# Start-up of the two-half GRU kernel (input and bias loads, order of the first products, fill counts before and during the scan) and its final step

A Trainium2 kernel in Tile, reviewed for correctness before it was run.

## The reference

~~~python
import numpy as np
import jax
import jax.numpy as jnp
def _softmax(x, axis=-1):
    return jax.nn.softmax(x, axis=axis)
def _gelu(x):
    return jax.nn.gelu(x, approximate=True)
def _silu(x):
    return jax.nn.silu(x)
def _sigmoid(x):
    return jax.nn.sigmoid(x)
def _layernorm(x, axis=-1, eps=1e-05):
    m = jnp.mean(x, axis=axis, keepdims=True)
    v = jnp.var(x, axis=axis, keepdims=True)
    return (x - m) / jnp.sqrt(v + eps)
def _scatter_add(tgt, idx, src, axis=0):
    return tgt.at[idx].add(src)
def _segment_sum(src, seg, n):
    return jax.ops.segment_sum(src, seg, n)
kernel_name = 'mk_cond_resid_d1_seqx_r2_fb1bed'
def setup_inputs(seed: int=0):
    np.random.seed(seed)
    _w = jnp.asarray
    def _rec_inputs():
        import jax
        import jax.numpy as jnp
        _rk = jax.random.key(seed)
        x = -0.000125 + 0.9999 * jax.random.normal(jax.random.fold_in(_rk, 1), (64, 128, 512), jnp.float32)
        _lenS = 128 - jax.random.randint(jax.random.fold_in(_rk, 7), (64,), 0, max(1, 128 // 4) + 1, jnp.int32)
        _lenS2 = 128 - jax.random.randint(jax.random.fold_in(_rk, 8), (64,), 0, max(1, 128 // 4) + 1, jnp.int32)
        cond_1024 = -0.00493535 + 1.00056 * jax.random.normal(jax.random.fold_in(_rk, 11), (64, 512), jnp.float32)
        return (x, cond_1024)
    x, cond_1024 = _rec_inputs()
    def _L0_cond_setup():
        import jax, jax.numpy as jnp
        import numpy as np
        INPUT_DIM = 512
        HIDDEN_DIM = 512
        CHUNK_SIZE = 4
        def _linear_params(key, fan_in, fan_out):
            kw, kb = jax.random.split(key)
            bound = 1.0 / np.sqrt(fan_in)
            W = jax.random.uniform(kw, (fan_in, fan_out), jnp.float32, -bound, bound)
            b = jax.random.uniform(kb, (fan_out,), jnp.float32, -bound, bound)
            return (W, b)
        def _gru_forward(x, h0, Wz, bz, Wr, br, Wh, bh, Wp, bp):
            B, T, D = x.shape
            t = jnp.arange(T)
            do_prop = ((t + 1) % CHUNK_SIZE == 0) & (t < T - 1)
            xs = jnp.transpose(x, (1, 0, 2))
            def step(h, inp):
                x_t, prop = inp
                comb = jnp.concatenate([x_t, h], axis=-1)
                z = jax.nn.sigmoid(comb @ Wz + bz)
                r = jax.nn.sigmoid(comb @ Wr + br)
                comb2 = jnp.concatenate([x_t, r * h], axis=-1)
                h_cand = jnp.tanh(comb2 @ Wh + bh)
                h_new = (1.0 - z) * h + z * h_cand
                h_next = jnp.where(prop, jnp.tanh(h_new @ Wp + bp), h_new)
                return (h_next, h_new)
            _, ys = jax.lax.scan(step, h0, (xs, do_prop))
            return jnp.transpose(ys, (1, 0, 2))
        key = jax.random.key(seed)
        ks = jax.random.split(key, 6)
        x = jax.random.normal(ks[0], (64, 256, INPUT_DIM), jnp.float32)
        h0 = jax.random.normal(ks[1], (64, HIDDEN_DIM), jnp.float32)
        Wz, bz = _linear_params(ks[2], INPUT_DIM + HIDDEN_DIM, HIDDEN_DIM)
        Wr, br = _linear_params(ks[3], INPUT_DIM + HIDDEN_DIM, HIDDEN_DIM)
        Wh, bh = _linear_params(ks[4], INPUT_DIM + HIDDEN_DIM, HIDDEN_DIM)
        Wp, bp = _linear_params(ks[5], HIDDEN_DIM, HIDDEN_DIM)
        return {'x': x, 'h0': h0, 'Wz': Wz, 'bz': bz, 'Wr': Wr, 'br': br, 'Wh': Wh, 'bh': bh, 'Wp': Wp, 'bp': bp}
    _L0_cond_all = _L0_cond_setup()
    _L0_cond_in = {k: v for k, v in _L0_cond_all.items() if k in ('Wz', 'bz', 'Wr', 'br', 'Wh', 'bh', 'Wp', 'bp')}
    del _L0_cond_all
    return {'x': x, 'cond_1024': cond_1024, 'L0_cond_Wz': _L0_cond_in['Wz'], 'L0_cond_bz': _L0_cond_in['bz'], 'L0_cond_Wr': _L0_cond_in['Wr'], 'L0_cond_br': _L0_cond_in['br'], 'L0_cond_Wh': _L0_cond_in['Wh'], 'L0_cond_bh': _L0_cond_in['bh'], 'L0_cond_Wp': _L0_cond_in['Wp'], 'L0_cond_bp': _L0_cond_in['bp']}
def reference(x, cond_1024, L0_cond_Wz, L0_cond_bz, L0_cond_Wr, L0_cond_br, L0_cond_Wh, L0_cond_bh, L0_cond_Wp, L0_cond_bp):
    import jax
    import jax.numpy as jnp
    def _L0_cond_ref(x, h0, Wz, bz, Wr, br, Wh, bh, Wp, bp):
        import jax, jax.numpy as jnp
        import numpy as np
        INPUT_DIM = 512
        HIDDEN_DIM = 512
        CHUNK_SIZE = 4
        def _linear_params(key, fan_in, fan_out):
            kw, kb = jax.random.split(key)
            bound = 1.0 / np.sqrt(fan_in)
            W = jax.random.uniform(kw, (fan_in, fan_out), jnp.float32, -bound, bound)
            b = jax.random.uniform(kb, (fan_out,), jnp.float32, -bound, bound)
            return (W, b)
        def _gru_forward(x, h0, Wz, bz, Wr, br, Wh, bh, Wp, bp):
            B, T, D = x.shape
            t = jnp.arange(T)
            do_prop = ((t + 1) % CHUNK_SIZE == 0) & (t < T - 1)
            xs = jnp.transpose(x, (1, 0, 2))
            def step(h, inp):
                x_t, prop = inp
                comb = jnp.concatenate([x_t, h], axis=-1)
                z = jax.nn.sigmoid(comb @ Wz + bz)
                r = jax.nn.sigmoid(comb @ Wr + br)
                comb2 = jnp.concatenate([x_t, r * h], axis=-1)
                h_cand = jnp.tanh(comb2 @ Wh + bh)
                h_new = (1.0 - z) * h + z * h_cand
                h_next = jnp.where(prop, jnp.tanh(h_new @ Wp + bp), h_new)
                return (h_next, h_new)
            _, ys = jax.lax.scan(step, h0, (xs, do_prop))
            return jnp.transpose(ys, (1, 0, 2))
        return _gru_forward(x, h0, Wz, bz, Wr, br, Wh, bh, Wp, bp)
    x = x + _L0_cond_ref(x, cond_1024, L0_cond_Wz, L0_cond_bz, L0_cond_Wr, L0_cond_br, L0_cond_Wh, L0_cond_bh, L0_cond_Wp, L0_cond_bp)
    return x
_drawn_inputs = setup_inputs
def setup_inputs(seed=0):
    import zlib
    import numpy as np
    out = dict(_drawn_inputs(seed))
    spreads = {}
    factors = {'L0_cond_bz': 28.431,
     'L0_cond_Wr': 23.515,
     'L0_cond_br': 64.0,
     'L0_cond_bh': 4.394,
     'L0_cond_bp': 7.723}
    for name, (base, spread) in spreads.items():
        noise = np.random.default_rng([zlib.crc32(name.encode()), seed]).standard_normal(out[name].shape)
        drawn = base * np.exp(spread * noise) if base else spread * noise
        out[name] = jnp.asarray(drawn.astype(out[name].dtype))
    for name, factor in factors.items():
        out[name] = (out[name] * factor).astype(out[name].dtype)
    return out
~~~

## The kernel before

This version passed the check below.

~~~python
from contextlib import ExitStack
import concourse.bass as bass
import concourse.tile as tile
from concourse import mybir
from concourse.bass import ts
from concourse.masks import make_identity
from concourse._compat import with_exitstack
F32 = mybir.dt.float32
BF16 = mybir.dt.bfloat16
U16 = mybir.dt.uint16
AF = mybir.ActivationFunctionType
ALU = mybir.AluOpType
PSUM = bass.MemoryType.PSUM
@with_exitstack
def kernel_body(
    ctx: ExitStack,
    tc: tile.TileContext,
    x: bass.AP,
    h0: bass.AP,
    Wz: bass.AP,
    bz: bass.AP,
    Wr: bass.AP,
    br: bass.AP,
    Wh: bass.AP,
    bh: bass.AP,
    Wp: bass.AP,
    bp: bass.AP,
    out: bass.AP,
):
    nc = tc.nc
    B, T, D = x.shape
    H = h0.shape[1]
    P = 128
    S = 2
    V = B // S
    NQ = P // V
    J = H // NQ
    C = 2
    K = D // P
    Q4 = 4
    CHUNK = 4
    FIRST = 2
    LAST = T // Q4 - 1
    R, Z, H_ = range(3)
    assert V * NQ == P and D == H and J == P and T % 8 == 0
    const = ctx.enter_context(tc.tile_pool(name="const", bufs=1))
    xrp = ctx.enter_context(tc.tile_pool(name="xr", bufs=2))
    one = ctx.enter_context(tc.tile_pool(name="one", bufs=1))
    xtp = ctx.enter_context(tc.tile_pool(name="xt", bufs=2))
    mbp = ctx.enter_context(tc.tile_pool(name="mb", bufs=3))
    two = ctx.enter_context(tc.tile_pool(name="two", bufs=2))
    ps_c = ctx.enter_context(tc.tile_pool(name="ps_c", bufs=1, space=PSUM))
    ctx.enter_context(tc.manual_schedule())
    zeros = one.tile([P, 4 * J], BF16, tag="cq", name="zeros")
    nc.vector.memset(zeros, 0.0)
    ones = const.tile([1, V], F32, name="ones")
    nc.gpsimd.memset(ones, 1.0)
    ident = const.tile([B, B], F32, name="ident")
    make_identity(nc, ident)
    wx = const.tile([P, K, 3, H], F32, name="wx")
    wh = [const.tile([P, K, H], F32, name=f"wh_{i}") for i in range(3)]
    wp = const.tile([P, K, H], F32, name="wp")
    tw_all = const.tile([P, 3, S * NQ * 3 * J // 2], F32, name="tw")
    tw = {
        n: tw_all[:, n - 2].rearrange("p (a q g u) -> p a q g u", a=S, q=NQ, g=3) for n in (2, 3, 4)
    }
    d5 = const.tile([P, S, NQ, 3, J // 2], F32, name="d5")
    din = const.tile([P, 3, NQ, 3, J // 4], F32, name="din")
    tt = const.tile([P, 7, 3, NQ, 3, J // 4], F32, name="tt")
    gates_in = (Wr, Wz, Wh)
    bias_row = tw_all.rearrange("p a b -> p (a b)")[0:1, : 3 * H].rearrange("p (i n) -> p i n", i=3)
    def part(q):
        return slice(q * V, (q + 1) * V)
    def load_x(tile_, t0, n, j=0, engs=(nc.sync, nc.sync)):
        for h in range(S):
            for q in (0, 2, 1, 3):
                engs[q // 2].dma_start(
                    out=tile_[part(q), j : j + n, h, :], in_=x[ts(h, V), t0 : t0 + n, ts(q, J)]
                )
    def load_w(wt, w, k0=0, k1=K, engs=(nc.sync, nc.sync)):
        for q in (0, 2, 1, 3):
            engs[q // 2].dma_start(
                out=wt[part(q), k0:k1, :],
                in_=w[q * P + k0 * V : q * P + k1 * V, :].rearrange("(k e) n -> e k n", e=V),
            )
    both_queues = (nc.sync, nc.scalar)
    xr = {}
    def new_xr(g):
        xr[g] = xrp.tile([P, Q4, S, J], F32, tag="xr", name=f"xr_{g}")
    def load_step(t, engs=both_queues):
        for q in (0, 2, 1, 3):
            engs[q // 2].dma_start(
                out=xr[0][part(q), t], in_=x[:, t, ts(q, J)].rearrange("(h b) u -> b h u", h=S)
            )
    def load_wx(i, k0, k1):
        nc.sync.dma_start(
            out=wx[:, k0:k1, i, :],
            in_=gates_in[i][:D].rearrange("(p k) n -> p k n", k=K)[:, k0:k1],
        )
    h_init = two.tile([P, S, J], F32, tag="h", name="h_init")
    bias_x = const.tile([P, C, S, 3, J // 2], F32, name="bias_x")
    bias_p = const.tile([P, S, J], F32, name="bias_p")
    new_xr(0)
    x_rows = one.tile([P, Q4, S, J], F32, tag="xs0", name="x_rows")[:B].rearrange(
        "b t h u -> b (t h u)"
    )
    for t in range(2):
        both_queues[t].dma_start(out=x_rows[:, ts(t, D)], in_=x[:, t, :])
    for k0 in (0, 2):
        load_wx(R, k0, k0 + 2)
    for i, b in enumerate((br, bh, bz)):
        nc.gpsimd.dma_start(out=bias_row[:, i, :], in_=b.rearrange("(o n) -> o n", o=1))
    dummy = const.tile([1, 1], F32, name="dummy")
    nc.scalar.activation(dummy, ones[:, 0:1], AF.Sigmoid)
    for i in (Z, H_):
        load_wx(i, 0, K)
    load_step(2, (nc.sync, nc.sync))
    held = const.tile([1, 1], F32, name="held")
    nc.gpsimd.tensor_copy(held, wx[0:1, 2, R, 0:1])
    for h in range(S):
        nc.gpsimd.dma_start(
            out=h_init[:, h, :],
            in_=h0[ts(h, V), :].rearrange("b (q j) -> q b j", q=NQ),
        )
    def load_wh(i):
        load_w(wh[i], gates_in[i][D:], engs=both_queues)
    xs = {}
    def load_xs(g):
        if g * Q4 < T:
            xs[g] = one.tile([P, Q4, S, J], F32, tag=f"xs{g % 2}", name=f"xs_{g}")
            load_x(xs[g], g * Q4, Q4)
    def later_loads():
        new_xr(1)
        load_x(xr[1], Q4, Q4)
        for t in range(2):
            for h in range(S):
                nc.sync.dma_start(
                    out=xr[0][:, t, h, :], in_=x[ts(h, V), t, :].rearrange("b (q u) -> q b u", q=NQ)
                )
        load_xs(2)
        load_w(wp, Wp)
        for q in range(NQ):
            nc.sync.dma_start(
                out=bias_p[part(q)],
                in_=bp.rearrange("(o d c j) -> c o d j", o=1, d=2, c=2)[q % 2].broadcast_to(
                    [V, S, J]
                ),
            )
    P_ = 3
    rec = [ps_c.tile([P, 2, 2, J], F32, name=f"rec_{n}") for n in ("0", "1", "z")]
    z = rec[2][:, 1]
    def gate_ps(i, h):
        return rec[2][:, 0] if i == Z else rec[h][:, 0 if i == R else 1]
    scratch = [ps_c.tile([P, 4 * J], F32, name=f"scratch_{n}") for n in "qraxy"]
    q_ps, r_ps, a_ps, *x_two = (
        s[:, : 3 * J].rearrange("p (m h v) -> p m h v", m=2, h=S) for s in scratch
    )
    q_bank, r_bank, a_bank, *x_banks = range(5)
    r_ = scratch[r_bank][:, 3 * J :]
    def quarters(v):
        return v.rearrange("p n (d c j) -> p c n d j", d=2, c=2)
    def spread(bank, rows, which):
        bank = bank.rearrange("p (i d j) -> p i d j", i=2, d=2)
        for h in range(S):
            for c in range(2):
                nc.tensor.matmul(
                    bank[part(2 * h + c), 0 : len(which)],
                    lhsT=ones,
                    rhs=quarters(bias_row[:, rows])[:, c],
                    start=True,
                    stop=True,
                )
        for j, i in enumerate(which):
            nc.scalar.copy(
                bias_x[:, :, :, i, :].rearrange("p n d u -> p d n u"),
                bank[:, j].rearrange("p d (n u) -> p d n u", n=C),
            )
    bias0 = bias_x[:, 0]
    bias_d = const.tile([P, S, 3, J // 2], F32, name="bias_d")
    def idle(n):
        for i in range(n):
            nc.tensor.matmul(
                rec[i // NQ % 3].rearrange("p a d n -> p (a d n)")[part(i % NQ)],
                lhsT=zeros[:, :V],
                rhs=zeros,
                start=True,
                stop=True,
            )
    def products(ps, h, left, rhs, start=False):
        for c in range(2):
            nc.tensor.matmul(
                ps[part(2 * h + c)],
                lhsT=left,
                rhs=rhs(c),
                start=start,
                stop=True,
                skip_group_check=True,
            )
    def gate(i, h, lT, w):
        for k in range(K):
            products(gate_ps(i, h), h, lT[:, h, ts(k, V)], lambda c: quarters(w)[:, c, k])
            yield S * J
    def product(ps, h, lT, w, k, start=False):
        c0, s0 = divmod(k, C)
        products(
            ps.rearrange("p (d j) -> p d j", d=2),
            h,
            lT[:, c0, s0 * B + h * V : s0 * B + (h + 1) * V],
            lambda c: quarters(w)[:, c, k],
            start,
        )
    def crossed(dst, h, i, func):
        for d in range(2):
            nc.scalar.activation(dst[ts(d, 2 * V)], gate_ps(i, h)[ts(h, 2 * V), d, :], func)
    def turn(dst, src):
        nc.vector.transpose(out=dst, in_=src)
    def new_T(tag, name):
        return two.tile([P, S, P], F32, tag=tag, name=name)
    xT = {}
    def join_x(g, i):
        if g * Q4 >= T:
            return
        if g not in xT:
            xT[g] = xtp.tile([P, Q4, C, P], F32, tag="xT", name=f"xT_{g}")
        src = xr[g] if g < FIRST else xs[g]
        nc.vector.transpose(
            out=xT[g][:, i].rearrange("p c (a h b) -> p h (c a) b", a=S, h=S),
            in_=src[:, i].rearrange("p h (e k) -> p h k e", k=K),
        )
    def turn_rows(t, bank):
        if 0 not in xT:
            xT[0] = xtp.tile([P, Q4, C, P], F32, tag="xT", name="xT_0")
        for k in range(K):
            nc.tensor.transpose(
                bank[:, ts(k, B)],
                x_rows[:, ts(t, D)].rearrange("b (p k) -> b k p", k=K)[:, k],
                ident,
            )
        nc.vector.tensor_copy(xT[0][:, t].rearrange("p c n -> p (c n)"), bank[:, : K * B])
    def outer(kb, nb, ka):
        return wx[:, kb * S + ka, :, :].rearrange("p g (q n u) -> p n q g u", q=NQ, n=C)[:, nb]
    OPERAND = {
        1: lambda ka: outer(0, 0, ka),
        2: lambda ka: outer(1, 0, ka),
        3: lambda ka: outer(1, 1, ka),
        4: lambda ka: tw[4][:, ka],
        5: lambda ka: d5[:, ka],
        6: lambda ka: tw[2][:, ka],
        7: lambda ka: tw[3][:, ka],
    }
    def inner(i, ka, na):
        return OPERAND[i](ka)[:, :, :, ts(na, J // 4)]
    def leftover(i):
        return din[:, i - 1] if i <= 3 else inner(i, 0, 1)
    def factor(i, j):
        return {
            1: lambda: inner(i, 0, 0),
            2: lambda: inner(i, 1, 0),
            3: lambda: inner(i, 1, 1),
            4: lambda: tt[:, i - 1, 2],
            5: lambda: leftover(i),
            6: lambda: tt[:, i - 1, 0],
            7: lambda: tt[:, i - 1, 1],
        }[j]()
    def sum_outer(n):
        for ka in range(S):
            if n == 3:
                nc.gpsimd.tensor_sub(tw[3][:, ka], outer(1, 1, ka), outer(0, 1, ka))
            elif n == 2:
                nc.gpsimd.tensor_add(tw[2][:, ka], tw[3][:, ka], outer(0, 0, ka))
            else:
                nc.gpsimd.tensor_sub(tw[4][:, ka], outer(1, 0, ka), tw[2][:, ka])
    def sum_outer_1(eng):
        for ka in range(S):
            eng.tensor_sub(d5[:, ka], outer(0, 1, ka), outer(0, 0, ka))
    def sum_inner(i, eng, gates=slice(0, 3)):
        def of(v):
            return v[:, :, gates]
        t = [of(tt[:, i - 1, n]) for n in range(3)]
        v = {ab: of(inner(i, *ab)) for ab in ((0, 0), (0, 1), (1, 0), (1, 1))}
        eng.tensor_sub(t[1], v[1, 1], v[0, 1])
        eng.tensor_add(t[0], t[1], v[0, 0])
        eng.tensor_sub(t[2], v[1, 0], t[0])
        eng.tensor_sub(of(leftover(i)), v[0, 1], v[0, 0])
    sx = {}
    def four(dst, top, low):
        half = B
        left, right = (lambda v: v[..., :half]), (lambda v: v[..., half:])
        nc.gpsimd.tensor_add(dst[0], left(low), right(low))
        nc.gpsimd.tensor_sub(dst[1], dst[0], left(top))
        nc.gpsimd.tensor_sub(dst[2], left(top), left(low))
        nc.gpsimd.tensor_sub(dst[3], right(top), dst[1])
    def sum_raw12(g):
        v = xT[g]
        sx[g, 12] = one.tile([P, 4, C, B], F32, tag="s12r", name=f"s12r_{g}")
        four([sx[g, 12][:, n] for n in range(4)], v[:, 0], v[:, 1])
    def sum_raw34(g):
        v = xT[g]
        sx[g, 34] = one.tile([P, 4, C, B], F32, tag="s73", name=f"s34r_{g}")
        four([sx[g, 34][:, n] for n in range(4)], v[:, 2], v[:, 3])
    def sum_raw4(g):
        v = xT[g]
        sx[g, 4] = one.tile([P, 4, B], F32, tag="s4r", name=f"s4r_{g}")
        four([sx[g, 4][:, n] for n in range(4)], v[:, 2, 1], v[:, 3, 1])
    def sum_s12(g):
        v = xT[g]
        o = sx[g, "o12"] = one.tile([P, 2, 2, P], F32, tag="o12", name=f"o12_{g}")
        nc.gpsimd.tensor_add(o[:, 0], v[:, 2:4, 0, :], v[:, 2:4, 1, :])
        nc.gpsimd.tensor_sub(o[:, 1], o[:, 0], v[:, 0:2, 0, :])
        s = sx[g, 56] = one.tile([P, 4, 2, B], F32, tag="s56", name=f"s56_{g}")
        four([s[:, n] for n in range(4)], o[:, :, 0], o[:, :, 1])
    def sum_s34(g):
        v = xT[g]
        o = sx[g, "o34"] = one.tile([P, 2, 2, P], F32, tag="o34", name=f"o34_{g}")
        nc.gpsimd.tensor_sub(o[:, 0], v[:, 0:2, 0, :], v[:, 2:4, 0, :])
        nc.gpsimd.tensor_sub(o[:, 1], v[:, 0:2, 1, :], sx[g, "o12"][:, 1])
        s = sx[g, 73] = one.tile([P, 4, 2, B], F32, tag="s73", name=f"s73_{g}")
        four([s[:, n] for n in range(4)], o[:, :, 0], o[:, :, 1])
    def lhs(g, i, j):
        if i in (1, 2):
            rows, s = (xT[g][:, 0, i - 1], xT[g][:, 1, i - 1]), lambda n: sx[g, 12][:, n, i - 1]
        elif i in (8, 9):
            rows, s = (xT[g][:, 2, i - 8], xT[g][:, 3, i - 8]), lambda n: sx[g, 34][:, n, i - 8]
        elif i == 4:
            rows, s = (xT[g][:, 2, 1], xT[g][:, 3, 1]), lambda n: sx[g, 4][:, n]
        else:
            key, tab, n0 = {
                5: ("o12", 56, 0), 6: ("o12", 56, 1), 7: ("o34", 73, 0), 3: ("o34", 73, 1)
            }[i]
            o = sx[g, key][:, n0]
            rows, s = (o[:, 0], o[:, 1]), lambda n: sx[g, tab][:, n, n0]
        if j in (1, 2):
            return rows[0][:, ts(j - 1, B)]
        if j == 4:
            return rows[1][:, ts(1, B)]
        return s({5: 0, 6: 1, 7: 2, 3: 3}[j])
    cp = {}
    G = {}
    def new_cp(q):
        if q not in cp:
            cp[q] = one.tile([P, C, 2, S, 3, J // 2], F32, tag=f"cp{q % 2}", name=f"cp_{q}")
            for b in range(2):
                G[2 * q + b] = cp[q][:, :, b]
    def seed(i, t, h):
        if t < T:
            rows = slice(None) if i == Z else ts(h, 2 * V)
            nc.scalar.copy(
                gate_ps(i, h)[rows].rearrange("p d (c n) -> p d c n", c=C),
                G[t][rows, :, :, i, :].rearrange("p c d n -> p d c n"),
            )
    queue = []
    place = [0, 0]
    reader = {}
    def put(units):
        for unit, cols, bank, end, read in units:
            queue.append((unit, cols, reader.get(bank, -1), end))
            for b in read:
                reader[b] = len(queue) - 1
    def fill(n, h):
        for _ in range(n):
            if place[h] == len(queue):
                return
            unit, cols, after, end = queue[place[h]]
            while h == 0 and after >= place[1]:
                yield 0
            unit(h)
            yield cols
            place[h] += 1
            if h == 1 and end is not None:
                end()
    def banks(t):
        first, second = scratch[:2] if t % 2 == 0 else scratch[2:4]
        rooms = (first[:, : S * J], first[:, S * J :], second[:, : S * J])
        return (rooms[0], rooms[2], rooms[1]) if t == T - 1 else rooms
    def add_bias(t, gates):
        new_cp(t // 2)
        for i in gates:
            nc.vector.tensor_add(
                G[t][:, :, :, i, :],
                banks(t)[i].rearrange("p (h c n) -> p c h n", h=S, c=C),
                bias_x[:, :, :, i, :],
            )
    def plain_unit(t, e, k, start, end=None, gates=()):
        g, i = divmod(t, Q4)
        bank = (q_bank, q_bank, r_bank) if t % 2 == 0 else (a_bank, a_bank, x_banks[0])
        if t == T - 1:
            bank = (a_bank, x_banks[0], a_bank)
        second = H_ if t == T - 1 else Z
        return (
            lambda h: product(
                banks(t)[e], h, xT[g][:, i], wx[:, :, e, :], k, start and e != second
            ),
            S * J,
            bank[e],
            end,
            {bank[e] for e in gates},
        )
    def plain(t, gates=(R, Z, H_)):
        order = [(e, k) for e in gates for k in range(K)]
        if t == Q4 - 1:
            order = [(e, k) for k in range(K) for e in gates]
        return [
            plain_unit(
                t,
                e,
                k,
                k == 0,
                *((lambda: add_bias(t, gates), gates) if t > 1 and (e, k) == order[-1] else ()),
            )
            for e, k in order
        ]
    MB = {}
    TERMS = {8: ((8, 1),), 9: ((9, 2),), 10: ((1, 5), (2, 3)), 11: ((8, 5), (9, 3))}
    def terms(i):
        return TERMS.get(i, ((i, i),))
    def batch(n, ms):
        def runs(ps):
            return ps.rearrange("p m h (g u) -> p m (h g) u", g=3)
        def unit(h, ps, m, j, e, start):
            g, i = ms[m]
            x_, w_ = terms(i)[e]
            right = factor(w_, j)
            products(
                ps[:, m].rearrange("p d (g u) -> p d g u", g=3),
                h,
                lhs(g, x_, j)[:, ts(h, V)],
                lambda c: right[:, c::2],
                start and m == 0 and e == 0,
            )
        def units(ps, j, start):
            return [
                lambda h, m=m, e=e: unit(h, ps, m, j, e, start)
                for m, (_, i) in enumerate(ms)
                for e in range(len(terms(i)))
            ]
        nm = len(ms)
        what = f"{ms[0][0]}_{ms[0][1]}"
        def blocks(b, a):
            return MB[what][:, :nm, b].rearrange("p m h g (a u) -> p m a (h g) u", a=2)[:, :, a]
        def copied(tag, name, ps):
            c = one.tile([P, 2, S, 3 * J // 4], F32, tag=tag, name=f"{name}_{what}")
            nc.scalar.copy(c[:, :nm], ps[:, :nm])
            return c
        x_ps, x_bank = x_two[len(T2) % 2], x_banks[len(T2) % 2]
        T2[what] = q1 = q2 = None
        def end_x():
            MB[what] = mbp.tile([P, 2, 2, S, 3, J // 2], F32, tag="mb", name=f"mb_{what}")
            for m, (g, i) in enumerate(ms):
                M[g, i] = MB[what][:, m]
            T2[what] = copied("cx", "cx", x_ps)
        def end_q():
            nonlocal q1
            q1 = copied("cq", "cq", q_ps)
        def end_r():
            nc.vector.tensor_add(T2[what][:, :nm], r_ps[:, :nm], T2[what][:, :nm])
            nc.vector.tensor_add(blocks(0, 0), runs(a_ps[:, :nm]), runs(q1[:, :nm]))
        def end_q2():
            nonlocal q2
            q2 = copied("cq", "cq2", q_ps)
            nc.vector.tensor_add(blocks(1, 1), runs(q_ps[:, :nm]), runs(T2[what][:, :nm]))
        def end_r2():
            nc.vector.tensor_add(blocks(0, 1), runs(r_ps[:, :nm]), runs(q2[:, :nm]))
            nc.vector.tensor_add(blocks(1, 0), runs(x_ps[:, :nm]), runs(q2[:, :nm]))
        seq = []
        for ps, bank, j, start, end, read in (
            (a_ps, a_bank, 2, True, None, ()),
            (x_ps, x_bank, 7, True, end_x, (x_bank,)),
            (q_ps, q_bank, 1, True, end_q, (q_bank,)),
            (r_ps, r_bank, 5, True, end_r, (r_bank, a_bank)),
            (x_ps, x_bank, 4, False, None, ()),
            (q_ps, q_bank, 6, False, end_q2, (q_bank,)),
            (r_ps, r_bank, 3, False, end_r2, (r_bank, x_bank)),
        ):
            us = units(ps, j, start)
            seq += [(u, 3 * J // 2, bank, None, ()) for u in us[:-1]]
            seq.append((us[-1], 3 * J // 2, bank, end, read))
        return seq
    M = {}
    T2 = {}
    def batches(g):
        if g * Q4 >= T:
            return []
        ms = [(g, i) for i in (1, 2, 6, 5, 7, 3, 4)]
        if g + 1 < LAST:
            ms += [(g + 1, i) for i in (1, 6, 2, 5, 3, 7, 4)]
        else:
            ms.pop()
        return sum((batch((g, n), ms[2 * n : 2 * n + 2]) for n in range(7) if 2 * n < len(ms)), [])
    def flat(v):
        return v.rearrange("p b h g u -> p (b h g u)")
    def add(dst, a, b):
        nc.gpsimd.tensor_add(dst, a, b)
    def with_bias(g, i, v):
        m = M[g, i].rearrange("p b d g u -> p b (d g u)")
        v = v.rearrange("p d g u -> p (d g u)")
        nc.gpsimd.tensor_add(m, m, v.unsqueeze(1).to_broadcast([P, 2, 3 * J]))
    def c_block(g, a, nb):
        new_cp(2 * g + a)
        return flat(cp[2 * g + a][:, nb])
    def m_(g, i):
        return flat(M[g, i])
    def outer_1(g):
        with_bias(g, 1, bias0)
    def outer_c11(g):
        add(c_block(g, 0, 0), m_(g, 1), m_(g, 2))
    def outer_u1(g):
        add(m_(g, 6), m_(g, 6), m_(g, 1))
    def outer_5(g):
        with_bias(g, 5, bias_d)
        add(c_block(g, 0, 1), m_(g, 6), m_(g, 5))
    def outer_c12(g):
        add(c_block(g, 0, 1), c_block(g, 0, 1), m_(g, 3))
    def outer_u2(g):
        add(m_(g, 7), m_(g, 7), m_(g, 6))
    def outer_c22(g):
        add(c_block(g, 1, 1), m_(g, 7), m_(g, 5))
    def outer_c21(g):
        add(c_block(g, 1, 0), m_(g, 7), m_(g, 4))
    def pair_left(a, p1, p2, g=1):
        with_bias(g, p2, bias0)
        add(c_block(g, a, 0), m_(g, p1), m_(g, p2))
    def pair_right(a, p1, x_, g=1):
        with_bias(g, x_, bias_x[:, 1])
        add(c_block(g, a, 1), m_(g, p1), m_(g, x_))
    PLACES = (
        (1, 7, 6), (1, 7, 0), (6, 8, 0), (6, 8, 0), (1, 8, 5), (1, 7, 0), (6, 8, 0), (6, 6, 0),
    )
    HEAD = {0: (4, 6, 0), 1: (8, 6, 0), 2: (16, 12, 0), 3: (8, 6, 8), 4: (6, 8, 0)}
    TAIL = {
        T - 10: (6, 8, 0), T - 9: (1, 7, 5), T - 8: (1, 7, 0), T - 7: (1, 5, 0), T - 6: (0, 5, 0),
        T - 5: (0, 4, 3), T - 4: (0, 5, 0), T - 3: (0, 4, 0), T - 2: (0, 4, 0), T - 1: (0, 0, 0),
    }
    def both(n):
        for _ in range(n):
            for h in range(S):
                for _ in fill(1, h):
                    pass
    def now(units):
        put(units)
        both(len(units))
    first = {i: [plain(t, (i,)) for t in range(2)] for i in (R, Z, H_)}
    idle(24)
    turn_rows(0, scratch[4])
    idle(8)
    turn_rows(1, scratch[3])
    idle(12)
    for half_k in (slice(0, 2), slice(2, K)):
        for t in range(2):
            now(first[R][t][half_k])
    spread(scratch[3], slice(0, 2), (R, H_))
    load_wh(R)
    load_step(3, (nc.sync, nc.sync))
    now(first[Z][0])
    for i in (1, 2):
        sum_inner(i, nc.vector, slice(0, 2))
    now(first[Z][1])
    for t in range(2):
        add_bias(t, (R,))
    for h in range(S):
        seed(R, 0, h)
    spread(scratch[4], slice(2, 3), (Z,))
    nc.gpsimd.tensor_sub(bias_d, bias_x[:, 1], bias0)
    load_wh(Z)
    for t in range(2):
        add_bias(t, (Z,))
    seed(Z, 0, 0)
    load_wh(H_)
    join_x(0, 2)
    hT = new_T("hT", "hT_init")
    for h in range(S):
        turn(hT[:, h, :], h_init[:, h, :])
    for i in (1, 2):
        sum_inner(i, nc.vector, slice(2, 3))
    now(sum(first[H_], []))
    for t in range(2):
        add_bias(t, (H_,))
    join_x(0, 3)
    sum_outer_1(nc.vector)
    nc.gpsimd.tensor_copy(held, d5[0:1, 1, 0, 0, 0:1])
    for i in (3, 5):
        sum_inner(i, nc.gpsimd)
    sum_outer(3)
    later_loads()
    put(plain(2, (R, Z)) + plain(3) + plain(2, (H_,)))
    both(9)
    state = {0: (h_init, hT)}
    def late(t):
        return t == T - 7 or t >= T - 5
    made = {}
    def shared(t, name, new):
        if (t, name) not in made:
            made[t, name] = new()
        return made[t, name]
    def new_two(name, t):
        return shared(t, name, lambda: two.tile([P, S, J], F32, tag=name, name=f"{name}_{t}"))
    def new_turned(tag, name, t):
        return shared(t, name, lambda: new_T(tag, f"{name}_{t}"))
    def begin(t):
        u = (t - 3) % 8
        even = FIRST + 2 * ((t - 3) // 8)
        if t == 1:
            put(batch((1, 0), [(1, 1), (1, 2)]))
        elif t == 2:
            put(batch((1, 1), [(1, 10), (1, 11)]) + batch((1, 2), [(1, 8), (1, 9)]))
        elif t == 3:
            put(batches(FIRST))
        elif u == 7:
            put(batches(even + 2))
        if t == T - 10:
            put(
                batch((LAST, 0), [(LAST - 1, 4), (LAST, 1)])
                + batch((LAST, 1), [(LAST, 2), (LAST, 10)])
                + plain(T - 1, (R,))[:2]
                + plain(T - 2)
                + plain(T - 1, (R,))[2:]
                + plain(T - 1, (Z,))
                + plain(T - 1, (H_,))
            )
    def behind_r(t, duo, u):
        odd = FIRST + 2 * duo + 1
        if t == 2:
            pair_left(0, 1, 2)
            sum_inner(7, nc.gpsimd)
        elif t == 3:
            pair_right(0, 1, 10)
        if t == 4:
            sum_inner(4, nc.gpsimd)
        if u == 0 and duo >= 1 and odd - 2 < LAST:
            outer_u2(odd - 2)
    def join(t, duo, u, n):
        even, odd = FIRST + 2 * duo, FIRST + 2 * duo + 1
        if t == 1:
            join_x(1, 2 + n)
        elif t == 2:
            join_x(2, n)
        elif t == 4:
            join_x(3, 2 * n)
            join_x(3, 2 * n + 1)
        elif n == 0:
            if duo >= 0 and u in (5, 6):
                join_x(even + 2, u - 5)
            elif duo >= 0 and u == 7:
                join_x(even + 2, 2)
                join_x(even + 2, 3)
            elif duo >= 1 and u == 1:
                join_x(odd, 0)
                join_x(odd, 1)
            elif duo >= 1 and u in (2, 3):
                join_x(odd, u)
    def behind_step(t, duo, u, h_new):
        g, j = divmod(t, Q4)
        even, odd = FIRST + 2 * duo, FIRST + 2 * duo + 1
        if t == T - 7:
            pair_left(0, 1, 2, LAST)
            pair_right(0, 1, 10, LAST)
        if t == 0:
            join_x(1, 0)
            join_x(1, 1)
            sum_raw12(1)
            sum_outer(2)
            sum_outer(4)
        if t == 3:
            pair_left(1, 8, 9)
            pair_right(1, 8, 11)
        if duo >= 0:
            if u == 0 and duo >= 1 and odd - 2 < LAST:
                outer_c22(odd - 2)
                outer_c21(odd - 2)
            if even * Q4 < T:
                if u == 0:
                    sum_s34(even)
                elif u == 1:
                    outer_1(even)
                    outer_c11(even)
                    sum_raw12(odd)
                elif u == 2:
                    outer_u1(even)
                    outer_5(even)
                    sum_raw4(even)
                elif u == 3:
                    outer_c12(even)
                    outer_u2(even)
                    outer_c22(even)
                    if odd < LAST:
                        sum_s12(odd)
                elif u == 4:
                    if odd < LAST:
                        sum_s34(odd)
                    outer_c21(even)
                    if odd < LAST:
                        outer_1(odd)
                elif u == 5 and odd < LAST:
                    sum_raw4(odd)
                elif u == 6 and odd < LAST:
                    outer_u1(odd)
                    outer_c11(odd)
                elif u == 7 and odd < LAST:
                    outer_5(odd)
                    outer_c12(odd)
        if duo >= -1 and (even + 2) * Q4 < T:
            if t == 2 or (u == 6 and duo >= 0):
                sum_raw12(even + 2)
            if u == 7:
                sum_s12(even + 2)
        if t < T - 1:
            nc.gpsimd.tensor_add(xr[g][:, j], xr[g][:, j], h_new)
        n = 0
        if t >= T - CHUNK:
            n = 3 if t == T - 2 else 0
        elif j == Q4 - 1:
            n = 4
        if n:
            for h in range(S):
                for q in range(NQ):
                    nc.sync.dma_start(
                        out=out[ts(h, V), t - n + 1 : t + 1, ts(q, J)],
                        in_=xr[g][part(q), j - n + 1 : j + 1, h, :],
                    )
        if j == 1 and g >= 1 and (g + 1) * Q4 < T:
            new_xr(g + 1)
            load_x(xr[g + 1], (g + 1) * Q4, Q4)
        if t in (1, 2):
            load_xs(t + 2)
        if duo >= 0:
            if u == 3:
                load_xs(odd + 2)
            elif u == 7:
                load_xs(even + 4)
    def half(h):
        for t in range(T):
            g, j = divmod(t, Q4)
            prop = j == CHUNK - 1 and t < T - 1
            last = t == T - 1
            duo, u = divmod(t - 3, 8)
            places = HEAD.get(t) or TAIL.get(t) or PLACES[u]
            if h == 0:
                begin(t)
            h_old, hT = state[t]
            yield from gate(R, h, hT, wh[R])
            if h == 1:
                behind_r(t, duo, u)
            rh, rhT = new_two("rh", t), new_turned("rhT", "rhT", t)
            crossed(r_, h, R, AF.Sigmoid)
            nc.vector.tensor_mul(rh[:, h, :], r_, h_old[:, h, :])
            turn(rhT[:, h, :], rh[:, h, :])
            if late(t) or t == 0:
                seed(H_, t, h)
            if t not in (3, T - 5):
                seed(R, t + 1, h)
            if h == 1:
                join(t, duo, u, 0)
            if t == 0:
                yield from fill(2 * K - 3, h)
            yield from gate(Z, h, hT, wh[Z])
            keep = new_two("keep", t)
            z_ = z
            if late(t):
                z_ = shared(t, "z", lambda: one.tile([P, S, J], F32, tag="o12", name=f"z_{t}"))
            def gate_z(part, halves, h_old=h_old, z_=z_, keep=keep):
                for i in halves:
                    crossed(z_[:, i, :], i, Z, AF.Sigmoid)
                nc.vector.scalar_tensor_tensor(
                    out=keep[:, part, :],
                    in0=z_[:, part, :],
                    scalar=1.0,
                    in1=h_old[:, part, :],
                    op0=ALU.subtract,
                    op1=ALU.mult,
                )
                if last:
                    o = xr[g][:, j, part, :]
                    nc.gpsimd.tensor_sub(o, o, keep[:, part, :])
            if h == 1:
                if late(t):
                    gate_z(0, (0,))
                    if last:
                        gate_z(1, (1,))
                else:
                    gate_z(slice(0, S), range(S))
                join(t, duo, u, 1)
                if t == 1:
                    sum_raw34(1)
                    sum_inner(6, nc.gpsimd)
                if t == 2:
                    for n in range(2, 4):
                        join_x(2, n)
            yield from fill(places[0], h)
            yield from gate(H_, h, rhT, wh[H_])
            h_new = new_two("h", t)
            cand = new_two("c", t)
            if late(t) and h == 1 and not last:
                gate_z(1, (1,))
            crossed(cand[:, h, :], h, H_, AF.Tanh)
            c = z_[:, h, :]
            nc.vector.tensor_mul(c, cand[:, h, :], c)
            if last:
                o = xr[g][:, j, h, :]
                nc.vector.tensor_add(o, c, o)
                (nc.sync, nc.scalar)[h].dma_start(
                    out=out[ts(h, V), t, :].rearrange("b (q n) -> q b n", q=NQ), in_=o
                )
                return
            hT = new_turned("hT", "hT", t)
            nc.vector.tensor_sub(h_new[:, h, :], c, keep[:, h, :])
            turn(hT[:, h, :], h_new[:, h, :])
            if prop:
                nc.scalar.copy(gate_ps(P_, h)[ts(h, 2 * V)], bias_p[ts(h, 2 * V)])
            elif not late(t + 1):
                seed(H_, t + 1, h)
            if h == 1:
                seed(Z, t + 1, 0)
            state[t + 1] = h_new, hT
            yield from fill(places[1], h)
            if prop:
                yield from gate(P_, h, hT, wp)
                h_next = new_two("hprop", t)
                hT = new_turned("hT", "hpT", t)
                crossed(h_next[:, h, :], h, P_, AF.Tanh)
                turn(hT[:, h, :], h_next[:, h, :])
                if t in (3, T - 5):
                    seed(R, t + 1, h)
                if not late(t + 1):
                    seed(H_, t + 1, h)
                state[t + 1] = h_next, hT
                yield from fill(places[2], h)
            if h == 1:
                behind_step(t, duo, u, h_new)
    LAG = 700
    halves = [half(0), half(1)]
    at = [0, LAG]
    live = [True, True]
    while any(live):
        h = 0 if live[0] and (not live[1] or at[0] <= at[1]) else 1
        cost = next(halves[h], None)
        if cost is None:
            live[h] = False
        elif cost == 0:
            at[1] += next(halves[1], 0)
        else:
            at[h] += cost
_INS = [
    "x",
    "cond_1024",
    "L0_cond_Wz",
    "L0_cond_bz",
    "L0_cond_Wr",
    "L0_cond_br",
    "L0_cond_Wh",
    "L0_cond_bh",
    "L0_cond_Wp",
    "L0_cond_bp",
]
_OUTS = [((64, 128, 512), "float32")]
def kernel(**inputs):
    import numpy as _np
    import concourse.bacc as _bacc
    import concourse.tile as _tile
    from concourse import mybir as _mybir
    from concourse.bass_utils import run_bass_kernel_spmd as _run
    nc = _bacc.Bacc("TRN2", target_bir_lowering=False, num_devices=1)
    arrays, args = {}, []
    for name in _INS:
        a = _np.ascontiguousarray(inputs[name])
        arrays[f"in_{name}_dram"] = a
        args.append(nc.dram_tensor(f"in_{name}_dram", a.shape, _mybir.dt.from_np(a.dtype), kind="ExternalInput").ap())
    for i, (shape, dtype) in enumerate(_OUTS):
        dt = _mybir.dt.from_np(_np.dtype(dtype))
        args.append(nc.dram_tensor(f"out_{i}_dram", shape, dt, kind="ExternalOutput").ap())
    with _tile.TileContext(nc) as tc:
        kernel_body(tc, *args)
    r = _run(nc, [arrays], core_ids=[0])
    got = tuple(r.results[0][f"out_{i}_dram"] for i in range(len(_OUTS)))
    return got[0]
~~~

## The change

The change shortens the start and the end of the kernel. Biases arrive already broadcast by DMA in `bias_in`, which replaces the ones-matmul `spread`. Weight loads are cut finer, so the first R and Z products start as their data lands, and steps 0 and 1 get their own PSUM rooms. The number of queue units done before the scan and the tail fill counts are retuned, and the last output store is split over two DMA queues.

~~~diff
--- before.py
+++ after.py
@@ -52,10 +52,8 @@
     ps_c = ctx.enter_context(tc.tile_pool(name="ps_c", bufs=1, space=PSUM))
     ctx.enter_context(tc.manual_schedule())
     zeros = one.tile([P, 4 * J], BF16, tag="cq", name="zeros")
     nc.vector.memset(zeros, 0.0)
-    ones = const.tile([1, V], F32, name="ones")
-    nc.gpsimd.memset(ones, 1.0)
     ident = const.tile([B, B], F32, name="ident")
     make_identity(nc, ident)
     wx = const.tile([P, K, 3, H], F32, name="wx")
     wh = [const.tile([P, K, H], F32, name=f"wh_{i}") for i in range(3)]
@@ -67,9 +65,11 @@
     d5 = const.tile([P, S, NQ, 3, J // 2], F32, name="d5")
     din = const.tile([P, 3, NQ, 3, J // 4], F32, name="din")
     tt = const.tile([P, 7, 3, NQ, 3, J // 4], F32, name="tt")
     gates_in = (Wr, Wz, Wh)
-    bias_row = tw_all.rearrange("p a b -> p (a b)")[0:1, : 3 * H].rearrange("p (i n) -> p i n", i=3)
+    bias_in = tw_all.rearrange("p a b -> p (a b)")[:, : 3 * S * J].rearrange(
+        "p (i d j) -> p i d j", i=3, d=S
+    )
     def part(q):
         return slice(q * V, (q + 1) * V)
     def load_x(tile_, t0, n, j=0, engs=(nc.sync, nc.sync)):
         for h in range(S):
@@ -91,10 +91,10 @@
         for q in (0, 2, 1, 3):
             engs[q // 2].dma_start(
                 out=xr[0][part(q), t], in_=x[:, t, ts(q, J)].rearrange("(h b) u -> b h u", h=S)
             )
-    def load_wx(i, k0, k1):
-        nc.sync.dma_start(
+    def load_wx(i, k0, k1, eng=nc.sync):
+        eng.dma_start(
             out=wx[:, k0:k1, i, :],
             in_=gates_in[i][:D].rearrange("(p k) n -> p k n", k=K)[:, k0:k1],
         )
     h_init = two.tile([P, S, J], F32, tag="h", name="h_init")
@@ -103,41 +103,50 @@
     new_xr(0)
     x_rows = one.tile([P, Q4, S, J], F32, tag="xs0", name="x_rows")[:B].rearrange(
         "b t h u -> b (t h u)"
     )
-    for t in range(2):
-        both_queues[t].dma_start(out=x_rows[:, ts(t, D)], in_=x[:, t, :])
-    for k0 in (0, 2):
-        load_wx(R, k0, k0 + 2)
-    for i, b in enumerate((br, bh, bz)):
-        nc.gpsimd.dma_start(out=bias_row[:, i, :], in_=b.rearrange("(o n) -> o n", o=1))
+    def load_rows(t, eng):
+        eng.dma_start(out=x_rows[:, ts(t, D)], in_=x[:, t, :])
+    load_rows(0, nc.sync)
+    load_wx(R, 0, 1, nc.scalar)
+    load_rows(1, nc.scalar)
+    for k in range(1, K):
+        load_wx(R, k, k + 1)
+    for k in (0, 2):
+        load_wx(Z, k, k + 2)
     dummy = const.tile([1, 1], F32, name="dummy")
-    nc.scalar.activation(dummy, ones[:, 0:1], AF.Sigmoid)
-    for i in (Z, H_):
-        load_wx(i, 0, K)
+    nc.scalar.activation(dummy, zeros[0:1, 0:1], AF.Sigmoid)
     load_step(2, (nc.sync, nc.sync))
+    for k in (0, 2):
+        load_wx(H_, k, k + 2)
     held = const.tile([1, 1], F32, name="held")
-    nc.gpsimd.tensor_copy(held, wx[0:1, 2, R, 0:1])
+    nc.gpsimd.tensor_copy(held, wx[0:1, 0, Z, 0:1])
+    def load_bias(i, b):
+        for q in range(NQ):
+            nc.gpsimd.dma_start(
+                out=bias_in[part(q), i],
+                in_=b.rearrange("(o d c j) -> c o d j", o=1, d=2, c=2)[q % 2].broadcast_to(
+                    [V, S, J]
+                ),
+            )
+    load_bias(R, br)
     for h in range(S):
         nc.gpsimd.dma_start(
             out=h_init[:, h, :],
             in_=h0[ts(h, V), :].rearrange("b (q j) -> q b j", q=NQ),
         )
+    load_bias(Z, bz)
+    load_bias(H_, bh)
     def load_wh(i):
-        load_w(wh[i], gates_in[i][D:], engs=both_queues)
+        load_w(wh[i], gates_in[i][D:])
     xs = {}
     def load_xs(g):
         if g * Q4 < T:
             xs[g] = one.tile([P, Q4, S, J], F32, tag=f"xs{g % 2}", name=f"xs_{g}")
             load_x(xs[g], g * Q4, Q4)
     def later_loads():
         new_xr(1)
         load_x(xr[1], Q4, Q4)
-        for t in range(2):
-            for h in range(S):
-                nc.sync.dma_start(
-                    out=xr[0][:, t, h, :], in_=x[ts(h, V), t, :].rearrange("b (q u) -> q b u", q=NQ)
-                )
         load_xs(2)
         load_w(wp, Wp)
         for q in range(NQ):
             nc.sync.dma_start(
@@ -158,24 +167,13 @@
     q_bank, r_bank, a_bank, *x_banks = range(5)
     r_ = scratch[r_bank][:, 3 * J :]
     def quarters(v):
         return v.rearrange("p n (d c j) -> p c n d j", d=2, c=2)
-    def spread(bank, rows, which):
-        bank = bank.rearrange("p (i d j) -> p i d j", i=2, d=2)
-        for h in range(S):
-            for c in range(2):
-                nc.tensor.matmul(
-                    bank[part(2 * h + c), 0 : len(which)],
-                    lhsT=ones,
-                    rhs=quarters(bias_row[:, rows])[:, c],
-                    start=True,
-                    stop=True,
-                )
-        for j, i in enumerate(which):
-            nc.scalar.copy(
-                bias_x[:, :, :, i, :].rearrange("p n d u -> p d n u"),
-                bank[:, j].rearrange("p d (n u) -> p d n u", n=C),
-            )
+    def place_bias(i):
+        nc.scalar.copy(
+            bias_x[:, :, :, i, :].rearrange("p n d u -> p d n u"),
+            bias_in[:, i].rearrange("p d (n u) -> p d n u", n=C),
+        )
     bias0 = bias_x[:, 0]
     bias_d = const.tile([P, S, 3, J // 2], F32, name="bias_d")
     def idle(n):
         for i in range(n):
@@ -369,8 +367,10 @@
             if h == 1 and end is not None:
                 end()
     def banks(t):
         first, second = scratch[:2] if t % 2 == 0 else scratch[2:4]
+        if t < 2:
+            return first[:, : S * J], second[:, : S * J], scratch[4][:, ts(t, S * J)]
         rooms = (first[:, : S * J], first[:, S * J :], second[:, : S * J])
         return (rooms[0], rooms[2], rooms[1]) if t == T - 1 else rooms
     def add_bias(t, gates):
         new_cp(t // 2)
@@ -384,9 +384,9 @@
         g, i = divmod(t, Q4)
         bank = (q_bank, q_bank, r_bank) if t % 2 == 0 else (a_bank, a_bank, x_banks[0])
         if t == T - 1:
             bank = (a_bank, x_banks[0], a_bank)
-        second = H_ if t == T - 1 else Z
+        second = H_ if t in (1, T - 1) else None if t == 0 else Z
         return (
             lambda h: product(
                 banks(t)[e], h, xT[g][:, i], wx[:, :, e, :], k, start and e != second
             ),
@@ -526,10 +526,10 @@
         (1, 7, 6), (1, 7, 0), (6, 8, 0), (6, 8, 0), (1, 8, 5), (1, 7, 0), (6, 8, 0), (6, 6, 0),
     )
     HEAD = {0: (4, 6, 0), 1: (8, 6, 0), 2: (16, 12, 0), 3: (8, 6, 8), 4: (6, 8, 0)}
     TAIL = {
-        T - 10: (6, 8, 0), T - 9: (1, 7, 5), T - 8: (1, 7, 0), T - 7: (1, 5, 0), T - 6: (0, 5, 0),
-        T - 5: (0, 4, 3), T - 4: (0, 5, 0), T - 3: (0, 4, 0), T - 2: (0, 4, 0), T - 1: (0, 0, 0),
+        T - 10: (6, 8, 0), T - 9: (1, 7, 5), T - 8: (1, 7, 0), T - 7: (0, 6, 0), T - 6: (0, 5, 0),
+        T - 5: (0, 4, 3), T - 4: (0, 4, 0), T - 3: (0, 4, 0), T - 2: (0, 5, 0), T - 1: (0, 0, 0),
     }
     def both(n):
         for _ in range(n):
             for h in range(S):
@@ -540,50 +540,54 @@
         both(len(units))
     first = {i: [plain(t, (i,)) for t in range(2)] for i in (R, Z, H_)}
     idle(24)
     turn_rows(0, scratch[4])
-    idle(8)
+    idle(4)
+    now(first[R][0][:1])
     turn_rows(1, scratch[3])
-    idle(12)
+    for t, k in ((0, 1), (1, 0), (1, 1), (0, 2), (1, 2), (0, 3), (1, 3)):
+        now([first[R][t][k]])
     for half_k in (slice(0, 2), slice(2, K)):
         for t in range(2):
-            now(first[R][t][half_k])
-    spread(scratch[3], slice(0, 2), (R, H_))
+            now(first[Z][t][half_k])
     load_wh(R)
     load_step(3, (nc.sync, nc.sync))
-    now(first[Z][0])
-    for i in (1, 2):
-        sum_inner(i, nc.vector, slice(0, 2))
-    now(first[Z][1])
+    load_x(xr[0], 0, 2)
+    load_wh(Z)
+    load_wh(H_)
+    sum_inner(1, nc.vector, slice(0, 2))
+    join_x(0, 2)
+    place_bias(R)
     for t in range(2):
         add_bias(t, (R,))
     for h in range(S):
         seed(R, 0, h)
-    spread(scratch[4], slice(2, 3), (Z,))
-    nc.gpsimd.tensor_sub(bias_d, bias_x[:, 1], bias0)
-    load_wh(Z)
+    sum_inner(2, nc.vector, slice(0, 2))
+    place_bias(Z)
     for t in range(2):
         add_bias(t, (Z,))
     seed(Z, 0, 0)
-    load_wh(H_)
-    join_x(0, 2)
     hT = new_T("hT", "hT_init")
     for h in range(S):
         turn(hT[:, h, :], h_init[:, h, :])
+    for half_k in (slice(0, 2), slice(2, K)):
+        for t in range(2):
+            now(first[H_][t][half_k])
+    sum_outer_1(nc.vector)
+    join_x(0, 3)
+    place_bias(H_)
+    for t in range(2):
+        add_bias(t, (H_,))
     for i in (1, 2):
         sum_inner(i, nc.vector, slice(2, 3))
-    now(sum(first[H_], []))
-    for t in range(2):
-        add_bias(t, (H_,))
-    join_x(0, 3)
-    sum_outer_1(nc.vector)
+    nc.gpsimd.tensor_sub(bias_d, bias_x[:, 1], bias0)
     nc.gpsimd.tensor_copy(held, d5[0:1, 1, 0, 0, 0:1])
     for i in (3, 5):
         sum_inner(i, nc.gpsimd)
     sum_outer(3)
     later_loads()
     put(plain(2, (R, Z)) + plain(3) + plain(2, (H_,)))
-    both(9)
+    both(8)
     state = {0: (h_init, hT)}
     def late(t):
         return t == T - 7 or t >= T - 5
     made = {}
@@ -768,9 +772,9 @@
                     op1=ALU.mult,
                 )
                 if last:
                     o = xr[g][:, j, part, :]
-                    nc.gpsimd.tensor_sub(o, o, keep[:, part, :])
+                    nc.vector.tensor_sub(o, o, keep[:, part, :])
             if h == 1:
                 if late(t):
                     gate_z(0, (0,))
                     if last:
@@ -795,11 +799,15 @@
             nc.vector.tensor_mul(c, cand[:, h, :], c)
             if last:
                 o = xr[g][:, j, h, :]
                 nc.vector.tensor_add(o, c, o)
-                (nc.sync, nc.scalar)[h].dma_start(
-                    out=out[ts(h, V), t, :].rearrange("b (q n) -> q b n", q=NQ), in_=o
-                )
+                if h == 0:
+                    nc.sync.dma_start(
+                        out=out[ts(h, V), t, :].rearrange("b (q n) -> q b n", q=NQ), in_=o
+                    )
+                else:
+                    for q in (0, 2, 1, 3):
+                        both_queues[q // 2].dma_start(out=out[ts(h, V), t, ts(q, J)], in_=o[part(q)])
                 return
             hT = new_turned("hT", "hT", t)
             nc.vector.tensor_sub(h_new[:, h, :], c, keep[:, h, :])
             turn(hT[:, h, :], h_new[:, h, :])
~~~

## The check

The check is the build for the chip, then a run in the instruction-level simulator with its race detector on. The run must end, and the outputs must be finite and agree with the reference within bounds. The ways it can end:

A. it passes
B. a data race: two accesses to the same memory (SBUF, PSUM or DRAM) that nothing orders, a PSUM bank conflict among them
C. a semaphore race: a wait that different increments can meet, or an increment or clear that is not ordered with a wait and can change what the wait sees
D. deadlock or hang: instructions wait on each other for ever, whether the build finds the cycle, the simulator stops, or the run times out
E. NaN or inf turns up in an output or on the way
F. wrong values: finite, but they differ from the reference by more than the check allows
G. a read of memory that was never written or still holds another tile's data, or an access out of bounds
H. the build refuses the kernel: no space, an operand or instruction that the hardware rules do not allow, or a check of the builder such as low-precision accumulation
I. the chip stops the program with an error

## The review, before the run

**Bias path: safe.** `load_bias` puts `b[d*256 + (q%2)*128 + j]` into `bias_in[part(q), i]`. The old `spread` gave the same values, and the `bias_p` load uses the same pattern. The gate order R, Z, H_ matches `place_bias`. `bias_in` lies in the `tw[2]` area, which is first rewritten by `sum_outer(2)` after step 0, a tracked write-after-read. `bias_d` is computed after all three `place_bias` calls.

**PSUM for steps 0 and 1: safe.** R and Z have separate banks and start at `k == 0`. The two H_ results share `scratch[4]` in columns 0–255 and 256–511. The t=0, k=0 unit runs for both halves before any t=1 unit, so its `start` clears the written bits in all four quadrants. The t=1 products (`second = H_`) then overwrite. The `turn_rows` copies out of `scratch[3]` and `scratch[4]` come earlier. `idle(24)` alone still covers all three `rec` banks in every quadrant, so the shorter idles lose no written bits.

**Loads and final step: safe.** `load_x(xr[0], 0, 2)` covers what `later_loads` dropped. `dummy` reads `zeros`, which is memset first. The shapes of the split output store agree. The start-up waits between ACT, DVE and PE form no cycle.

**Fill counts: least trust.** `both(9)` became `both(8)`, while `HEAD` and `fill(2 * K - 3, h)` are unchanged. Counted from the `put` that precedes it:
- The first list has 8 + 12 + 4 = 24 units.
- Step 0 does 5 + 4 + 6 = 15. The total is 24 before the change and 23 now.
- `begin(1)` adds `batch((1, 0), [(1, 1), (1, 2)])`: seven groups of two, 14 units, numbers 25–38.
- Step 1 does 8 + 6 = 14. The total is 38 before and 37 now.

The late `add_bias(2, (H_,))` survives. Half 1 reaches it at cost 700 + 9216 = 9916, and `seed(H_, 2, 0)` comes at 11584.

The batch does not survive. Unit 38 carries `end_r2`, which writes `blocks(0, 1)` and `blocks(1, 0)` of `MB`. In step 2, half 1 runs `gate(R, ...)` and then `behind_r`, whose first call is `pair_left(0, 1, 2)`. Only later does `fill(16)` perform unit 38.

So `with_bias(1, 2, bias0)` and `add(c_block(1, 0, 0), m_(1, 1), m_(1, 2))` are emitted while half of `M[1, 1]` and `M[1, 2]` has no writer. `M` already has its keys from `end_x`, so Python raises nothing. Tile orders accesses in program order, so it makes the later `end_r2` wait for this read instead of feeding it.

`mb_1_1` is the first tile in its `mbp` slot, so those bytes were never written and hold the simulator's NaN fill. The result goes into `G[4]`, then through `seed` into the gates. `end_r2` afterwards also overwrites the bias added to `M[1, 2]`.

The stall in `fill` does not help. It guards only half 0 against PSUM reuse, and half 1's position at `behind_r` is fixed at 37 units.

The same missing unit recurs:
- `pair_right(0, 1, 10)` at step 3 needs 66 units and has 65.
- Each period, `outer_u2(odd - 2)` at `u == 0` needs the 98th unit of its period and has 97.

The tail does close under the new count. After step T-8, 31 units remain, and 6 + 5 + 7 + 4 + 4 + 5 = 31.

The first symptom is a read of unwritten SBUF. It may be reported as NaN.

Chances: A 6%, B 2%, C 1%, D 2%, E 34%, F 5%, G 48%, H 2%, I 0%.

Forecast: G

## The result

The version read memory that it had not written, or went out of bounds.

~~~text
RuntimeError: Attempt to read data for sbuf tensor mb_1_1_658 (id: 43) accessed memory that's partially uninitialized
~~~

## The repair

A later version passed the same check. Against the failing version:

~~~diff
--- before.py
+++ after.py
@@ -754,7 +754,7 @@
             if h == 1:
                 join(t, duo, u, 0)
             if t == 0:
-                yield from fill(2 * K - 3, h)
+                yield from fill(2 * K - 2, h)
             yield from gate(Z, h, hT, wh[Z])
             keep = new_two("keep", t)
             z_ = z
~~~

## Why

**The fault.** The change turned `both(9)` into `both(8)`, so one queued unit fewer is performed before the scan starts. `HEAD` and `fill(2 * K - 3, h)` stayed as they were. Readers of a batch's results do not wait for a unit number. They stand at fixed places in the trace, so it is the fill counts, `PLACES` and `TAIL` among them, that have to put writer before reader.

**The count for half 1.** Only half 1 runs the `end` callbacks.
- `put(plain(2, (R, Z)) + plain(3) + plain(2, (H_,)))` queues 8 + 12 + 4 = 24 units.
- `both(8)` does 8. Step 0 does 5 (`2 * K - 3` with K = 4), then 4 and 6 from `HEAD[0]`. The total is 23, where it had been 24.
- `begin(1)` queues `batch((1, 0), [(1, 1), (1, 2)])`, which is seven groups of two units, numbers 25 to 38.
- Step 1 does 8 + 6 from `HEAD[1]`. The total is 37, where it had been 38.

Unit 38 carries `end_r2`, which writes `blocks(0, 1)` and `blocks(1, 0)` of the batch's tile. `end_r` and `end_q2` have already written `blocks(0, 0)` and `blocks(1, 1)`.

**The order of events.** In step 2, half 1 runs `gate(R, ...)` and then `behind_r`, whose first call is `pair_left(0, 1, 2)`. Its `with_bias` reads and rewrites `M[1, 2]`, and its `add` then reads `M[1, 1]` and `M[1, 2]`. Both are views of the tile named `mb_1_1`. The step's first `fill`, which would perform unit 38, comes later in the code.

The keys of `M` are set in `end_x`, so Python finds nothing missing. Tile orders accesses as the code emits them, so the late `end_r2` is held behind this read rather than ahead of it.

The message fits: it names `mb_1_1` and says "partially uninitialized", and exactly half of the tile's blocks had been written. It does not name the reading instruction. In code order the first reader is the `tensor_add` in `with_bias`.

**The repair.** `fill(2 * K - 2, h)` makes step 0 do 6 + 4 + 6, so 8 + 16 = 24 units are done when step 0 ends and 38 when step 1 ends. `end_r2` is then emitted before `pair_left`, and Tile orders the read behind the write. This cures the fault and does not merely quiet the check, because the missing product is now computed before it is used.

The repair is that one line. The new bias loads, the PSUM rooms for steps 0 and 1, the tail counts and the split output store remain in the version that passed. They have no part in this failure. Going back to `both(9)` would restore the same totals (not run).

**Later places one unit short.** By the same arithmetic, the following would also have come too early. The run stopped before them, so none is shown.
- `pair_right(0, 1, 10)` in step 3 had 65 of 66 units.
- `outer_u2(odd - 2)` at `u == 0` had 97 of the 98 units of its period.
- `pair_left` and `pair_right` for `LAST` at step T-7 had 76 units, counted from step T-13, of the 77 that end `batch((LAST, 1), ...)`.

The repair supplies the missing unit to all of them.

## On a chip

Yes: on a chip the adds in `pair_left` would take whatever bytes lay in the unwritten half of `mb_1_1` and carry them through `G` and `seed` into the gates of steps 4 and 5, so the output would be wrong. This rests on the code and was not run on a chip.

## The review in hindsight

The review named the tile, the reader, the missing write and the letter. The deciding step was to count units from the `put` to each consumer: "The total is 38 before and 37 now." It then noted that `behind_r` stands before step 2's first `fill`.

One statement is too kind: "The tail does close under the new count." The sum 6 + 5 + 7 + 4 + 4 + 5 = 31 shows only that the queue is empty by the end. It does not show that each reader comes late enough.

`behind_step` at `T - 7` calls `pair_left(0, 1, 2, LAST)` and `pair_right(0, 1, 10, LAST)`. These need the 42 units of `batches(LAST - 1)`, then 14 and 21, which is 77. The steps from T-13 to T-7 do 14 + 8 + 14 + 14 + 13 + 8 + 6 = 77, less the one unit owed. So the tail was short in the middle as well (not run). This does not alter the forecast.

## What to carry to other kernels

Where work is taken from a queue by fixed counts and its readers stand at fixed trace positions, a change to one count that no other count makes up can move every later write against its reader. Recount the units done against the number of the unit that writes each result, at every reader and not only at the end of the queue. Tile cannot repair such a slip, since it orders a read and a write as the code emits them. A dictionary entry made before the last piece of its tile is written will not reveal it in Python either.
